# A change to a kernel

A Trainium2 kernel in raw Bass. Each change is traced through the code before it is run; then its result is given, and at the end why.

## The inputs

The reference program's inputs, by name, type and shape:

~~~text
x: float32 [8, 112, 512]
ctx_2048: float32 [8, 375, 512]
mask_BxS2_ik0: int32 [8, 375]
L0_xattn_ln1_w: float32 [512]
L0_xattn_ln1_b: float32 [512]
L0_xattn_ln2_w: float32 [512]
L0_xattn_ln2_b: float32 [512]
L0_xattn_maa_x: float32 [512]
L0_xattn_maa_w1: float32 [512, 160]
L0_xattn_maa_w2: float32 [5, 32, 512]
L0_xattn_maa_stack: float32 [5, 512]
L0_xattn_time_decay: float32 [512]
L0_xattn_decay_w1: float32 [512, 64]
L0_xattn_decay_w2: float32 [64, 512]
L0_xattn_faaaa: float32 [32, 16]
L0_xattn_Wr: float32 [512, 512]
L0_xattn_Wk: float32 [512, 512]
L0_xattn_Wv: float32 [512, 512]
L0_xattn_Wg: float32 [512, 512]
L0_xattn_Wo: float32 [512, 512]
L0_xattn_gn_w: float32 [512]
L0_xattn_gn_b: float32 [512]
L0_xattn_ffn_maa_k: float32 [512]
L0_xattn_ffn_maa_r: float32 [512]
L0_xattn_ffn_Wk: float32 [512, 512]
L0_xattn_ffn_Wr: float32 [512, 512]
L0_xattn_ffn_Wv: float32 [512, 512]
L1_xattn_ln1_scale: float32 [512]
L1_xattn_ln1_offset: float32 [512]
L1_xattn_wq1: float32 [512, 2048]
L1_xattn_bq1: float32 [2048]
L1_xattn_wk1: float32 [512, 2048]
L1_xattn_bk1: float32 [2048]
L1_xattn_wv1: float32 [512, 2048]
L1_xattn_bv1: float32 [2048]
L1_xattn_wo1: float32 [2048, 512]
L1_xattn_bo1: float32 [512]
L1_xattn_bias_k1: float32 [1, 1, 16, 128]
L1_xattn_bias_v1: float32 [1, 1, 16, 128]
L1_xattn_ln2_scale: float32 [512]
L1_xattn_ln2_offset: float32 [512]
L1_xattn_wq2: float32 [512, 2048]
L1_xattn_bq2: float32 [2048]
L1_xattn_wk2: float32 [512, 2048]
L1_xattn_bk2: float32 [2048]
L1_xattn_wv2: float32 [512, 2048]
L1_xattn_bv2: float32 [2048]
L1_xattn_wo2: float32 [2048, 512]
L1_xattn_bo2: float32 [512]
L1_xattn_bias_k2: float32 [1, 1, 16, 128]
L1_xattn_bias_v2: float32 [1, 1, 16, 128]
L1_xattn_ln_mlp_scale: float32 [512]
L1_xattn_ln_mlp_offset: float32 [512]
L1_xattn_w_fc1: float32 [512, 2048]
L1_xattn_b_fc1: float32 [2048]
L1_xattn_w_fc2: float32 [2048, 512]
L1_xattn_b_fc2: float32 [512]
L2_xattn_q_w: float32 [512, 512]
L2_xattn_q_b: float32 [512]
L2_xattn_kv_w: float32 [512, 1024]
L2_xattn_kv_b: float32 [1024]
L2_xattn_out_w: float32 [512, 512]
L2_xattn_out_b: float32 [512]
L2_xattn_postnorm_w: float32 [512]
L2_xattn_mlp_w1: float32 [512, 2048]
L2_xattn_mlp_b1: float32 [2048]
L2_xattn_mlp_w2: float32 [2048, 512]
L2_xattn_mlp_b2: float32 [512]
L3_xattn_w_q: float32 [512, 512]
L3_xattn_w_k: float32 [512, 512]
L3_xattn_w_v: float32 [512, 512]
L3_xattn_w_o: float32 [512, 512]
L3_xattn_alpha: float32 []
~~~

## The kernel

This version passes the check below. Parts that the changes do not touch are left out, as marked.

~~~python
from contextlib import ExitStack
import numpy as np
import concourse.bass as bass
from concourse import mybir
F32 = mybir.dt.float32
F32R = mybir.dt.float32r
I32 = mybir.dt.int32
ACT = mybir.ActivationFunctionType
ALU = mybir.AluOpType
AX = mybir.AxisListType
P = 128
B, T, D = 8, 112, 512
S = 375
SP = S + 1
C = D // P
NT = B * T
HALF = NT // 2
HB = B // 2
H0, S0 = 32, 16
HK, G = 4, 4
# ... lines 21 to 25 left out
SCALE1 = 128.0 ** -0.5
# ... lines 27 to 51 left out
def build(nc, x_in, ctx_in, ctxT_in, prev_in, s0_in, mask_in, w_in, vec_in, rows_in, bv_in,
# ... lines 53 to 57 left out
    class Engine:
        def __init__(self, eng, name):
            self.eng, self.sem, self.count, self.seen = eng, sem(name), 0, {}
        def wait(self, *tokens):
            for token in tokens:
                if token is None:
                    continue
                if isinstance(token, list):
                    self.wait(*token)
                    continue
                s, n = token
                if self.seen.get(s.name, 0) < n:
                    self.eng.wait_ge(s, n)
                    self.seen[s.name] = n
        def done(self, instruction):
            self.count += 1
            instruction.then_inc(self.sem, 1)
            return (self.sem, self.count)
        def last(self):
            return (self.sem, self.count) if self.count else None
    pe = Engine(nc.tensor, "pe_done")
# ... lines 79 to 85 left out
        def start(self, dst, src, *after):
            sp.wait((self.sem, self.count) if self.count else None, *after)
            sp.eng.dma_start(dst, src).then_inc(self.sem, 16)
            self.count += 16
            return (self.sem, self.count)
# ... lines 91 to 103 left out
    X = sb("residual", [T, B, D])
    Hh = sb("act_hi", [P, C, NT], F32R)
    Hl = sb("act_lo", [P, C, NT], F32R)
# ... lines 107 to 109 left out
    mv = sb("mean_var", [T, HB, 2])
    rstd = sb("rstd", [T, HB, 2])
    minus_half = sb("minus_half", [T, HB])
    Z = sb("normalised", [T, D])
    row = sb("bias_row", [T, D])
    bank = [stack.enter_context(nc.psum_tensor(f"bank{i}", [P, 512], F32)) for i in range(8)]
    def V(name, i, n=P):
        return vec[0:n, VEC_AT[name][0] + i:VEC_AT[name][0] + i + 1]
    class Ring:
        def __init__(self, banks):
            self.banks, self.free, self.at = banks, {b: None for b in banks}, 0
        def take(self):
            i = self.banks[self.at % len(self.banks)]
            self.at += 1
            pe.wait(self.free[i])
            return i
# ... lines 126 to 146 left out
    def feed_weights():
        n = w_state["split"]
        if n == len(ORDER) or n >= NSLOT and (n - NSLOT) not in w_free:
            return
        slot, free = n % NSLOT, w_free.get(n - NSLOT)
        act.wait(w_state["loaded"], free)
        his, los = [], []
        for c in range(0, C, 2):
            his.append(act.done(nc.scalar.copy(Wh[:, slot, c:c + 2, :], Wraw[:, c:c + 2, :])))
        pool.wait(w_state["loaded"], free)
        for i, c in enumerate(range(0, C, 2)):
            pool.wait(his[i])
            los.append(pool.done(nc.gpsimd.tensor_tensor(
                Wl[:, slot, c:c + 2, :], Wraw[:, c:c + 2, :], Wh[:, slot, c:c + 2, :].bitcast(F32),
                ALU.subtract)))
        w_ready[n] = his + los
        w_state["raw_free"] = his + los
        w_state["split"] += 1
        stage_next_weight()
    w_state["use"] = 0
    class Weight:
# ... lines 168 to 172 left out
        def need(self):
            while w_state["split"] <= self.n:
                feed_weights()
            pe.wait(w_ready[self.n])
        def block(self, c, a, n):
            return Wh[:, self.slot, c, a:a + n], Wl[:, self.slot, c, a:a + n]
        def give_up(self):
            w_free[self.n] = [pe.last()]
    def mm3(dst, left, right, first, last):
        nc.tensor.matmul(dst, left[0], right[0], start=first, stop=False)
        nc.tensor.matmul(dst, left[0], right[1], start=False, stop=False)
        return nc.tensor.matmul(dst, left[1], right[0], start=False, stop=last)
    def split_psum(src, hi, lo, ready, free=(), bias=None):
        act.wait(ready, *free)
        if bias is None:
            t_hi = act.done(nc.scalar.copy(hi, src))
        else:
            t_hi = act.done(nc.scalar.activation(hi, src, ACT.Identity, bias=bias))
        dve.wait(ready, t_hi, *free)
        if bias is None:
            t_lo = dve.done(nc.vector.tensor_tensor(lo, src, hi.bitcast(F32), ALU.subtract))
        else:
            t_lo = dve.done(nc.vector.scalar_tensor_tensor(
                out=lo, in0=src, scalar=bias, in1=hi.bitcast(F32), op0=ALU.add, op1=ALU.subtract))
        return [t_hi, t_lo]
    def split_sbuf(src, hi, lo, ready, free=()):
        act.wait(ready, *free)
        t_hi = act.done(nc.scalar.copy(hi, src))
        pool.wait(ready, t_hi, *free)
        t_lo = pool.done(nc.gpsimd.tensor_tensor(lo, src, hi.bitcast(F32), ALU.subtract))
        return [t_hi, t_lo]
    def inverse_root(n, src, eps, ready):
        dve.wait(ready)
        t = dve.done(nc.vector.tensor_scalar(rstd[:, 0:n, 1], src, eps, None, ALU.add))
        pool.wait(t)
        return pool.done(nc.gpsimd.tensor_tensor(rstd[:, 0:n, 0], rstd[:, 0:n, 1], minus_half[:, 0:n], ALU.pow))
    def moments(srcs, ready):
        for k, src in enumerate(srcs):
            dve.wait(ready[k])
            t = dve.done(nc.vector.bn_stats(stats[:, k, :], src))
        for k, src in enumerate(srcs):
            dve.wait(t)
            t = dve.done(nc.vector.bn_aggr(mv[:, k, :], stats[:, k, :]))
        return inverse_root(len(srcs), mv[:, 0:len(srcs), 1], 1e-5, t)
    def turn(ring, z, ready):
        i = ring.take()
        pe.wait(ready)
        for c in range(C):
            m = nc.tensor.transpose(bank[i][:, c * T:(c + 1) * T], z[:, c * P:(c + 1) * P], ident[0:T, 0:T])
        return i, pe.done(m)
    z_read = [None]
    def normalised_turn(ring, src, k, t_root):
        dve.wait(t_root, z_read[0])
# ... lines 226 to 237 stand in the diff
                ts.append(act.done(nc.scalar.activation(at, at, ACT.Identity, scale=V(scale, c), bias=V(offset, c))))
            cols = slice(b * T, (b + 1) * T)
# ... lines 240 to 248 stand in the diff
    phase.append(ExitStack())
    stack.enter_context(phase[-1])
    ring = Ring([0, 1, 2, 3, 4, 5])
    y_banks = [6, 7]
    xn = sb("xn", [P, C, HB, T + 1])
    sx = sb("sx", [P, C, HB, T])
    tmp = sb("tmp", [P, 2, HB, T + 1])
    mx = sb("mx", [P, 2, HB, T])
    x5 = sb("x5", [P, 2, HB, T])
# ... lines 258 to 267 left out
    s0 = sb("s0", [P, C, S0, B])
# ... lines 269 to 277 left out
    AB = [ab2[:, 0], ab2[:, 1], tmp[:, 0], tmp[:, 1]]
    YB = [yb2[:, 0], yb2[:, 1], x5[:, 0], x5[:, 1]]
    NB = 4
    c0 = sem("const0")
    n = 0
    for dst, src in ((prev[:], prev_in), (maa_w1[:], maa_w1_in), (maa_w2[:], maa_w2_in[0:P]),
                     (maa_w24[:], maa_w2_in[P:P + 32]), (dec_w1[:], dec_w1_in), (dec_w2[:], dec_w2_in),
                     (heads[:], heads_in), (place[:], place_in), (pick_in[:], pick_in_dram), (s0[:], s0_in)):
        nc.sync.dma_start(dst, src).then_inc(c0, 16)
        n += 16
    consts0 = (c0, n)
# ... lines 289 to 293 left out
    Xs = [([Hh[:, c, k * HALF:(k + 1) * HALF] for c in range(C)], [Hl[:, c, k * HALF:(k + 1) * HALF] for c in range(C)])
# ... lines 295 to 298 left out
    scratch = {"tmp": [None, None], "x5": [None, None], "mx": [None, None]}
    t_prep = {}
    def prepare(half):
        b0 = half * HB
        t_xn, t_sx = [], []
        got = t_prep[half] = {"xn": t_xn, "sx": t_sx}
        def first():
            got["root"] = moments([X[:, b0 + k, :] for k in range(HB)], [constants] * HB)
        def norm(k):
            i, t, _ = normalised_turn(ring, X[:, b0 + k, :], k, got["root"])
            act.wait(t, last_mix)
            ts = [act.done(nc.scalar.activation(xn[:, c, k, 1:T + 1], bank[i][:, c * T:(c + 1) * T], ACT.Identity,
                                                scale=V("ln1_w", c), bias=V("ln1_b", c))) for c in range(C)]
            ring.free[i] = ts
            t_xn.extend(ts)
        def shift():
            act.wait(consts0, last_mix)
            t_xn.append(act.done(nc.scalar.copy(xn[:, :, :, 0], prev[:, 1, :, b0:b0 + HB])))
            pool.wait(t_xn, last_mix)
            for c in range(C):
                t_sx.append(pool.done(nc.gpsimd.tensor_tensor(sx[:, c], xn[:, c, :, 0:T], xn[:, c, :, 1:T + 1],
                                                              ALU.subtract)))
        def low_rank():
            i1, i2 = ring.take(), ring.take()
            pe.wait(consts0)
            for c in range(C):
                dve.wait(t_xn, t_sx[c], scratch["mx"][c % 2])
                t = dve.done(nc.vector.scalar_tensor_tensor(out=mx[:, c % 2], in0=sx[:, c], scalar=V("maa_x", c),
                                                            in1=xn[:, c, :, 1:T + 1], op0=ALU.mult, op1=ALU.add))
                pe.wait(t)
                nc.tensor.matmul(bank[i1][:, 0:HALF], maa_w1[:, c, 0:P], flat(mx[:, c % 2]), start=c == 0, stop=c == C - 1)
                scratch["mx"][c % 2] = pe.done(nc.tensor.matmul(
                    bank[i2][0:32, 0:HALF], maa_w1[:, c, P:160], flat(mx[:, c % 2]), start=c == 0, stop=c == C - 1))
            act.wait(scratch["mx"][1], last_mix)
            got["th"] = [act.done(nc.scalar.activation(th[:], bank[i1][:, 0:HALF], ACT.Tanh)),
                         act.done(nc.scalar.activation(th4[:], bank[i2][0:32, 0:HALF], ACT.Tanh))]
            ring.free[i1] = ring.free[i2] = got["th"]
        return [first, lambda: norm(0), lambda: norm(1), lambda: norm(2), lambda: norm(3), shift, low_rank]
    def mixed(half, j, k):
        got = t_prep[half]
        out_t = []
        pe.wait(got["th"])
        for c in range(C):
            i = ring.take()
            if j < 4:
                left, right = maa_w2[32 * j:32 * j + 32, c * P:(c + 1) * P], th[32 * j:32 * j + 32, :]
            else:
                left, right = maa_w24[:, c * P:(c + 1) * P], th4[:]
            t = pe.done(nc.tensor.matmul(bank[i][:, 0:HALF], left, right, start=True, stop=True))
            s = c % 2
            dve.wait(t, scratch["tmp"][s], got["sx"])
            t = dve.done(nc.vector.scalar_tensor_tensor(
# ... lines 351 to 358 stand in the diff
            out_t.append(ts)
        return out_t
    def project_block(weight, o, k, t_in):
        i = ring.take()
        for c in range(C):
            pe.wait(t_in[c])
            m = mm3(bank[i][:, 0:HALF], weight.block(c, o * P, P), (Xs[k][0][c], Xs[k][1][c]), c == 0, c == C - 1)
        xs_read[k] = t = pe.done(m)
        return i, t
    first_steps = prepare(0)
    first_steps[0]()
    feed_weights()
    for f in first_steps[1:]:
        f()
    dve.wait(consts0)
# ... lines 374 to 380 stand in the diff
        b0 = half * HB
        t_in1 = mixed(half, 1, 0)
        feed_weights()
        t_in0 = mixed(half, 0, 1)
        i = ring.take()
        for c in range(C):
            pe.wait(t_in1[c])
            nc.tensor.matmul(bank[i][0:64, 0:HALF], dec_w1[:, c, :], Xs[0][0][c].bitcast(F32), start=c == 0, stop=False)
# ... lines 389 to 391 left out
        ring.free[i] = t_thd = act.done(nc.scalar.activation(thd[:], bank[i][0:64, 0:HALF], ACT.Tanh))
        t_in3 = mixed(half, 3, 0)
        feed_weights()
        pe.wait(t_thd)
        t_w = []
        for c in range(C):
            i = ring.take()
# ... lines 399 to 401 left out
            ring.free[i] = t = act.done(nc.scalar.activation(
                inner, by_batch(bank[i][:, 0:HALF]), ACT.Exp, bias=V("time_decay", c)))
            act.wait(t)
            t_w.append(act.done(nc.scalar.activation(inner, inner, ACT.Exp, scale=-1.0)))
        t_k, t_r, t_v = [], [], []
        wk = Weight("k")
        wk.need()
        for o in range(C):
            i, t = project_block(wk, o, 1, t_in0)
            act.wait(t)
            ring.free[i] = t = act.done(nc.scalar.copy(flat(kT[:, o]), bank[i][:, 0:HALF]))
            t_k.append(t)
        wk.give_up()
        feed_weights()
# ... lines 416 to 418 left out
        for o in range(C):
            i, t = project_block(wr, o, 0, t_in3)
            act.wait(t)
            ring.free[i] = t = act.done(nc.scalar.copy(flat(rT[:, o]), bank[i][:, 0:HALF]))
            t_r.append(t)
        wr.give_up()
        feed_weights()
        wv = Weight("v")
        wv.need()
        for o in range(C):
# ... lines 429 to 431 left out
            t_v.append(ts)
        wv.give_up()
        feed_weights()
        t_in4 = mixed(half, 4, 1)
        last_mix = [pool.last(), pe.last(), dve.last()]
        t_att = []
        for o in range(C):
            s = o % 2
            dve.wait(t_k[o], t_r[o], t_v[o], scratch["tmp"][s], scratch["x5"][s], att_read)
# ... lines 441 to 444 left out
            scratch["tmp"][s] = t = pe.done(nc.tensor.matmul(bank[i][:, 0:HALF], heads[:], tmp[:, s, :, 0:T], start=True, stop=True))
            dve.wait(t)
            t1 = dve.done(nc.vector.tensor_tensor(flat(att[:, o]), bank[i][:, 0:HALF], vh[o].bitcast(F32), ALU.mult))
            ring.free[i] = t2 = dve.done(nc.vector.tensor_tensor(flat(x5[:, s]), bank[i][:, 0:HALF], vl[o].bitcast(F32), ALU.mult))
            dve.wait(t1, t2)
            t_att.append(dve.done(nc.vector.tensor_tensor(flat(att[:, o]), flat(att[:, o]), flat(x5[:, s]), ALU.add)))
            scratch["x5"][s] = t_att[-1]
        ab_free[2:4], yb_free[2:4] = scratch["tmp"], scratch["x5"]
# ... lines 453 to 456 left out
        steps = [(o, d) for o in range(C) for d in range(S0)]
        picked = {}
        var_read = [None, None]
        def spread(n):
            if n < len(steps):
                o, d = steps[n]
                i = pick_ring.take()
                pe.wait(t_v[o], t_pick_made)
                nc.tensor.matmul(bank[i][:, 0:HALF], pick[:, d, :], vh[o], start=True, stop=False)
                picked[n] = i, pe.done(nc.tensor.matmul(bank[i][:, 0:HALF], pick[:, d, :], vl[o], start=False, stop=True))
        def sum_rows(n, t):
            o, d = steps[n]
# ... lines 469 to 472 left out
            yb_free[n % NB] = t = pe.done(nc.tensor.matmul(
                bank[j][:, 0:HALF], place[:, S0 - 1 - d:S0 - 1 - d + P], flat(YB[n % NB]),
                start=d == 0, stop=d == S0 - 1))
            if d == S0 - 1:
                dve.wait(t, t_att[o])
                ring.free[j] = t_att[o] = dve.done(nc.vector.tensor_tensor(
                    flat(att[:, o]), bank[j][:, 0:HALF], flat(att[:, o]), ALU.add))
# ... lines 480 to 484 left out
        def centre(o):
            i = ring.take()
# ... lines 487 to 489 left out
            ring.free[i] = t_c[o] = dve.done(nc.vector.scalar_tensor_tensor(
                out=flat(att[:, o]), in0=bank[i][:, 0:HALF], scalar=-1.0 / S0, in1=flat(att[:, o]),
                op0=ALU.mult, op1=ALU.add))
        def variance(o):
            s = o % 2
            pool.wait(t_c[o], scratch["mx"][s])
            t = pool.done(nc.gpsimd.tensor_tensor(flat(mx[:, s]), flat(att[:, o]), flat(att[:, o]), ALU.mult))
            i = ring.take()
            pe.wait(t)
            scratch["mx"][s] = t = pe.done(nc.tensor.matmul(bank[i][:, 0:HALF], heads[:], flat(mx[:, s]), start=True, stop=True))
            dve.wait(t, t_y_of[o])
            ring.free[i] = t_c[o] = dve.done(nc.vector.tensor_scalar(flat(rT[:, o]), bank[i][:, 0:HALF], 1.0 / S0, 1e-5,
                                                                     ALU.mult, ALU.add))
        prep = prepare(1) if half == 0 else []
        ahead, lag = 3, 2
# ... lines 505 to 522 stand in the diff
            sums.append((n, t))
            if len(sums) > lag:
                sum_rows(*sums.pop(0))
            if o > 0 and d == 4:
                gate(o - 1)
            if o > 0 and d == 7:
                centre(o - 1)
            if o > 0 and d == 10:
                variance(o - 1)
            if prep and d in (2, 12):
                prep.pop(0)()
            if n in (20, 40):
                feed_weights()
        for x in sums:
            sum_rows(*x)
        ring.banks = [0, 1, 2, 3, 4, 5]
        gate(C - 1)
        wg.give_up()
        centre(C - 1)
        variance(C - 1)
        scratch["tmp"], scratch["x5"] = ab_free[2:4], yb_free[2:4]
# ... lines 544 to 546 left out
        t_root = []
        for o in range(C):
            act.wait(t_c[o])
            t_root.append(act.done(nc.scalar.activation(flat(rT[:, o]), flat(rT[:, o]), ACT.Sqrt)))
        for o in range(C):
            dve.wait(t_root[o])
            t = dve.done(nc.vector.reciprocal(flat(rT[:, o]), flat(rT[:, o])))
            dve.wait(t)
            t = dve.done(nc.vector.scalar_tensor_tensor(out=flat(att[:, o]), in0=flat(att[:, o]), scalar=V("gn_w", o),
                                                        in1=flat(rT[:, o]), op0=ALU.mult, op1=ALU.mult))
            dve.wait(t, t_g[o])
            t = dve.done(nc.vector.scalar_tensor_tensor(out=flat(att[:, o]), in0=flat(att[:, o]), scalar=V("gn_b", o),
                                                        in1=flat(kT[:, o]), op0=ALU.add, op1=ALU.mult))
            t_gn.append(split_sbuf(flat(att[:, o]), Xs[0][0][o], Xs[0][1][o], t, [pe.last()]))
        att_read = t_gn
        wo = Weight("o")
        wo.need()
        for i4 in range(HB):
            i = ring.take()
            for c in range(C):
                pe.wait(t_gn[c])
                m = mm3(bank[i][0:T, :], (Xs[0][0][c][:, i4 * T:(i4 + 1) * T], Xs[0][1][c][:, i4 * T:(i4 + 1) * T]),
                        wo.block(c, 0, D), c == 0, c == C - 1)
            xs_read[0] = t = pe.done(m)
            dve.wait(t)
            ring.free[i] = dve.done(nc.vector.tensor_tensor(X[:, b0 + i4, :], bank[i][0:T, :], X[:, b0 + i4, :], ALU.add))
        wo.give_up()
        feed_weights()
    new_phase()
    ring = Ring(list(range(8)))
    xn = sb("xn1", [P, C, B, T + 1])
# ... lines 578 to 586 left out
    t_row = load_row("bo1")
    t_xn, t_sx = {}, {}
    act.wait(t_prev)
    t_p = act.done(nc.scalar.copy(xn[:, :, :, 0], prev[:, 0, :, :]))
    xm_free = [None, None]
    n_xm = 0
    def ffn_norm(half):
        bs = range(half * HB, half * HB + HB)
        t_root = moments([X[:, b, :] for b in bs], [None] * HB)
        ts = [t_p]
        for k, b in enumerate(bs):
            i, t, _ = normalised_turn(ring, X[:, b, :], k, t_root)
            act.wait(t)
            for c in range(C):
                ring.free[i] = t = act.done(nc.scalar.activation(
                    xn[:, c, b, 1:T + 1], bank[i][:, c * T:(c + 1) * T], ACT.Identity, scale=V("ln2_w", c),
                    bias=V("ln2_b", c)))
# ... lines 604 to 610 left out
    def ffn_mix(name, half, hi, lo):
        nonlocal n_xm
        ts = []
        for c in range(C):
            s = n_xm % 2
            n_xm += 1
            bs = slice(half * HB, half * HB + HB)
            dve.wait(t_sx[half, c], t_xn[half], xm_free[s])
            t = dve.done(nc.vector.scalar_tensor_tensor(out=xm[:, s], in0=sx[:, c, bs], scalar=V(name, c),
                                                        in1=xn[:, c, bs, 1:T + 1], op0=ALU.mult, op1=ALU.add))
            cols = slice(half * HALF, (half + 1) * HALF)
            xm_free[s] = split_sbuf(flat(xm[:, s]), hi[:, c, cols], lo[:, c, cols], t)
            ts.append(xm_free[s])
# ... lines 624 to 630 left out
    def receptance(half, t_in):
        wr.need()
        for b in range(half * HB, half * HB + HB):
            i = ring.take()
            for c in range(C):
                pe.wait(t_in[c])
                m = mm3(bank[i][0:T, :], (kh[:, c, b * T:(b + 1) * T], kl[:, c, b * T:(b + 1) * T]), wr.block(c, 0, D),
# ... lines 638 to 641 left out
        return pe.last()
    def ffn_keys(half, kh_free):
        nonlocal n_xm
        wk.need()
        cols = slice(half * HALF, (half + 1) * HALF)
        for o in range(C):
            i = ring.take()
            for c in range(C):
                pe.wait(t_km[half][c])
                m = mm3(bank[i][:, 0:HALF], wk.block(c, o * P, P), (Hh[:, c, cols], Hl[:, c, cols]), c == 0, c == C - 1)
# ... lines 652 to 657 left out
            t = dve.done(nc.vector.tensor_tensor(flat(xm[:, s]), flat(xm[:, s]), flat(xm[:, s]), ALU.mult))
            t_kk[half, o] = xm_free[s] = split_sbuf(flat(xm[:, s]), kh[:, o, cols], kl[:, o, cols], t, [kh_free])
    ffn_norm(0)
    t_r0 = ffn_mix("ffn_maa_r", 0, kh, kl)
    t_km[0] = ffn_mix("ffn_maa_k", 0, Hh, Hl)
# ... lines 663 to 665 left out
    t_km[1] = ffn_mix("ffn_maa_k", 1, Hh, Hl)
    feed_weights()
    ffn_keys(0, r0_read)
    r1_read = receptance(1, t_r1)
    wr.give_up()
    ffn_keys(1, r1_read)
    wk.give_up()
    wv.need()
    ft = [None, None]
# ... lines 675 to 680 stand in the diff
            pe.wait(t_kk[b // HB, c])
            m = mm3(bank[i][0:T, :], (kh[:, c, b * T:(b + 1) * T], kl[:, c, b * T:(b + 1) * T]), wv.block(c, 0, D),
                    c == 0, c == C - 1)
        t = pe.done(m)
        dve.wait(t, t_rr[b], ft[b % 2])
# ... lines 686 to 697 stand in the diff
    cxl = sb("ctx_lo", [P, 2, C, SP], F32R)
    qg = sb("q_group", [P, HK, NT])
    qh = sb("q_hi", [P, HK, T], F32R)
    ql = sb("q_lo", [P, HK, T], F32R)
    Kh = sb("K_hi", [P, HK, SP], F32R)
    Kl = sb("K_lo", [P, HK, SP], F32R)
    Vt = sb("V", [P, 3, D])
    Pm = sb("probs", [T, HK, SP])
    PT = sb("probs_T", [P, HK, 3, T])
    oh = sb("o_hi", [P, HK, T], F32R)
    ol = sb("o_lo", [P, HK, T], F32R)
    bv = sb("v_bias", [P, 2, D])
    mxs = sb("max", [T, HK])
    nb = sb("minus_max", [T, HK])
    ssum = sb("sum", [T, HK])
    rsum = sb("inv_sum", [T, HK])
    ctx_stream = Stream("ctx_loaded")
    bv_stream = Stream("bv_loaded")
    units = [(layer, g, b) for layer in (1, 2) for g in range(G) for b in range(B)]
# ... lines 717 to 723 left out
    def split_ctx(n):
        if n < len(units):
            s = n % 2
            ts = []
            for c in range(0, C, 2):
                ts += split_sbuf(ctx_raw[:, c:c + 2, :], cxh[:, s, c:c + 2, :], cxl[:, s, c:c + 2, :],
                                 ctx_loaded[0], [cx_free[s]])
            cx_ready[s] = ctx_raw_free[0] = ts
# ... lines 732 to 739 stand in the diff
        t_pt = []
        def transposes(h):
            i = work.take()
            pe.wait(t_p[h])
            for j, (k0, kn) in enumerate(KTILES):
                m = nc.tensor.transpose(bank[i][0:kn, j * T:(j + 1) * T], Pm[:, h, k0:k0 + kn], ident[0:T, 0:T])
            t = pe.done(m)
            e, f = (act, nc.scalar.copy) if h % 2 else (dve, nc.vector.tensor_copy)
            e.wait(t, free["PT"])
            work.free[i] = t2 = e.done(f(PT[:, h].rearrange("p j t -> p (j t)"), bank[i][:, 0:3 * T]))
            t_pt.append(t2)
            if h == HK - 1:
                free["P"] = t
        def values():
            i = work.take()
            pe.wait(t_pt, t_vs)
            for h in range(HK):
                for j, (k0, kn) in enumerate(KTILES):
# ... lines 758 to 760 left out
            free["V"] = free["PT"] = t
            ts = split_psum(bank[i][:, 0:HK * T], oh[:].rearrange("p h t -> p (h t)"),
                            ol[:].rearrange("p h t -> p (h t)"), t, [free["o"]])
            work.free[i] = ts
            u["t_o"] = ts
        def outputs():
            i = work.take()
            wo_block.need()
            pe.wait(u["t_o"])
            for h in range(HK):
                m = mm3(bank[i][0:T, :], (oh[:, h, :], ol[:, h, :]), wo_block.block(h, 0, D), h == 0, h == HK - 1)
            free["o"] = t = pe.done(m)
            dve.wait(t, t_x[b])
# ... lines 774 to 786 stand in the diff
            wk = Weight(f"k{layer}_{g}")
            wv = Weight(f"v{layer}_{g}")
# ... lines 789 to 829 stand in the diff
                pe.wait(cxr)
                t_ks = []
                for h in range(HK):
                    i = work.take()
                    for c in range(C):
                        m = mm3(bank[i][:, 0:SP], wk.block(c, h * P, P), (cxh[:, s, c, :], cxl[:, s, c, :]),
                                c == 0, c == C - 1)
                    t = pe.done(m)
                    ts = split_psum(bank[i][:, 0:S], Kh[:, h, 0:S], Kl[:, h, 0:S], t, [free["K"]],
# ... lines 839 to 850 stand in the diff
                    for c in range(C):
# ... lines 852 to 871 stand in the diff
                                    True, True))
                    dve.wait(t)
# ... lines 874 to 900 stand in the diff
        Gl = sb(f"g_lo_{tag}", [P, C, NT], F32R)
        gf_free = [None, None]
        gh_free = [None, None]
        n = 0
        for g in range(4):
            w1 = Weight(f"m{tag}a_{g}")
            w2 = Weight(f"m{tag}b_{g}")
            w1.need()
            t_g = {}
            for half in range(2):
                cols = slice(half * HALF, (half + 1) * HALF)
                pe.wait(t_h[half * HB:half * HB + HB])
                for o in range(C):
                    i = ring.take()
                    for c in range(C):
                        m = mm3(bank[i][:, 0:HALF], w1.block(c, o * P, P), (Hh[:, c, cols], Hl[:, c, cols]),
# ... lines 917 to 921 left out
                    ring.free[i] = t = act.done(nc.scalar.activation(Gf[:, s], bank[i][:, 0:HALF], func,
                                                                     bias=V(bias, g * C + o)))
                    t_g[half, o] = gf_free[s] = split_sbuf(Gf[:, s], Gh[:, o, cols], Gl[:, o, cols], t, [gh_free[half]])
                if half == 0:
                    feed_weights()
            w1.give_up()
            w2.need()
            for b in range(B):
                i = ring.take()
                for o in range(C):
                    pe.wait(t_g[b // HB, o])
                    m = mm3(bank[i][0:T, :], (Gh[:, o, b * T:(b + 1) * T], Gl[:, o, b * T:(b + 1) * T]),
                            w2.block(o, 0, D), o == 0, o == C - 1)
                t = pe.done(m)
                gh_free[b // HB] = t
                dve.wait(t, t_x[b])
                ring.free[i] = t_x[b] = dve.done(nc.vector.tensor_tensor(X[:, b, :], bank[i][0:T, :], X[:, b, :], ALU.add))
                if b == HB:
                    feed_weights()
            w2.give_up()
        return t_x
    new_phase()
    ring = Ring(list(range(8)))
    t_h = [normed[b][0] for b in range(B)]
    mlp("1", "b_fc1", ACT.Gelu, t_h, [normed[b][1] for b in range(B)])
    new_phase()
    ring = Ring([0, 1, 2, 3])
    ctx_raw = sb("ctx_raw2", [P, C, SP])
    q2 = sb("q2", [P, C, NT])
    qh = sb("q2_hi", [P, C, T], F32R)
    ql = sb("q2_lo", [P, C, T], F32R)
# ... lines 953 to 963 left out
    mxs = sb("max2", [T, H2])
    nb = sb("minus_max2", [T, H2])
    ssum = sb("sum2", [T, 2, H2])
    rsum = sb("inv_sum2", [T, H2])
# ... lines 968 to 976 left out
    for b in range(B):
        i, t = turn(ring, X[:, b, :], None)
        cols = slice(b * T, (b + 1) * T)
        ts = split_psum(bank[i][:, 0:C * T].rearrange("p (c t) -> p c t", c=C), Hh[:, :, cols], Hl[:, :, cols], t)
        ring.free[i] = ts
        t_h.append(ts)
    def project2(weight, half, bias, dst, free):
        cols = slice(half * HALF, (half + 1) * HALF)
        pe.wait(t_h[half * HB:half * HB + HB])
        ts = []
# ... lines 987 to 995 left out
    wq = Weight("p_q")
    wq.need()
    t_q = []
    for half in range(2):
# ... lines 1000 to 1002 left out
    wk, wv, wo = Weight("p_k"), Weight("p_v"), Weight("p_o")
# ... lines 1004 to 1025 left out
    def keys(b, o):
# ... lines 1027 to 1031 left out
        ring.free[i] = t_ks[o] = split_psum(bank[i][:, 0:SP], Kh[:, o, 0:SP], Kl[:, o, 0:SP], t, [key_read[o]],
                                            bias=V("k2_b", o))
# ... lines 1034 to 1039 left out
    def values(b, j):
        nonlocal cx_free
        k0, kn = KTILES2[j]
        cols = slice(b * T, (b + 1) * T)
# ... lines 1044 to 1051 left out
        ring.free[i] = t_vs[b % 2, j] = e.done(f(Vt[0:kn, b % 2, j, :], bank[i][0:kn, :]))
    def queries(b):
        nonlocal t_qs, t_mask, t_mask_in
        t_qs = split_sbuf(q2[:, :, b * T:(b + 1) * T], qh[:], ql[:], t_q, key_read)
        dve.wait(t_mask_in, logits_read)
        t_mask = dve.done(nc.vector.tensor_scalar(mask[:, 0:SP], mask_i[:], 0.0, GAP, ALU.is_equal, ALU.mult))
        if b + 1 < B:
            t_mask_in = mask_stream.start(mask_i[:], mask_in[b + 1], t_mask)
    t_e = [None] * 4
    def logits(b, o):
        pe.wait(t_qs, t_ks[o], t_klat_split)
        t_m = []
# ... lines 1064 to 1074 left out
        dve.wait(t_m)
        t = dve.done(nc.vector.tensor_scalar(nb[:, 4 * o:4 * o + 4], mxs[:, 4 * o:4 * o + 4], -SCALE2, None, ALU.mult))
        act.wait(t)
        for k in range(4):
            h = 4 * o + k
            t_e[k] = act.done(nc.scalar.activation(Pm[:, k, :], Pm[:, k, :], ACT.Exp, bias=nb[:, h:h + 1],
                                                   scale=SCALE2, accum_out=ssum[:, b % 2, h:h + 1]))
    o_bank = {}
    def block(b, o):
        nonlocal n_head
        later = []
        def transposes(k):
            nonlocal n_head
            s = n_head % NPT
            n_head += 1
            i = ring.take()
            pe.wait(t_e[k])
            for j, (k0, kn) in enumerate(KTILES2):
                m = nc.tensor.transpose(bank[i][0:kn, j * T:(j + 1) * T], Pm[:, k, k0:k0 + kn], ident[0:T, 0:T])
            prob_read[k] = t = pe.done(m)
            act.wait(t, pt_read[s])
            ring.free[i] = t = act.done(nc.scalar.copy(PT[:, s].rearrange("p j t -> p (j t)"), bank[i][:, 0:4 * T]))
            later.append((k, s, t))
        def product():
            k, s, t = later.pop(0)
            h = 4 * o + k
            pe.wait(t, [t_vs[b % 2, j] for j in range(4)])
            for j, (k0, kn) in enumerate(KTILES2):
                m = nc.tensor.matmul(bank[o_bank[b]][0:T, h * D2:(h + 1) * D2], PT[0:kn, s, j, :],
                                     Vt[0:kn, b % 2, j, h * D2:(h + 1) * D2], start=j == 0, stop=j == 3)
            pt_read[s] = value_read[b % 2] = pe.done(m)
        if o == 0:
            o_bank[b] = ring.take()
            ring.banks = [i for i in ring.banks if i != o_bank[b]]
        transposes(0)
        transposes(1)
        for k in range(2, 4):
            transposes(k)
            product()
        product()
        product()
    def divide(b):
        i = o_bank[b]
        dve.wait(act.last(), value_read[b % 2], a_read)
# ... lines 1119 to 1123 left out
        ring.free[i] = t
        ring.banks = ring.banks + [i]
        return t
    late = {}
    def turn_attended(b):
        cols = slice(b * T, (b + 1) * T)
        i, t = turn(ring, A[:], late["A"])
        act.wait(t, value_proj[b])
        ts = [act.done(nc.scalar.activation(Hh[:, c, cols], bank[i][:, c * T:(c + 1) * T], ACT.Identity,
                                            bias=V("v2_b", c))) for c in range(C)]
        dve.wait(ts)
        ts = ts + [dve.done(nc.vector.scalar_tensor_tensor(
            out=Hl[:, c, cols], in0=bank[i][:, c * T:(c + 1) * T], scalar=V("v2_b", c),
            in1=Hh[:, c, cols].bitcast(F32), op0=ALU.add, op1=ALU.subtract)) for c in range(C)]
        ring.free[i] = ts
        late["AT"], late["A_turned"] = ts, t
    def project_out(b):
        nonlocal a_read
        cols = slice(b * T, (b + 1) * T)
# ... lines 1143 to 1149 left out
        ring.free[i] = t = dve.done(nc.vector.tensor_tensor(A[:], bank[i][0:T, :], o_row[:], ALU.add))
# ... lines 1151 to 1162 left out
    def turn_normed(b):
        nonlocal a_read
        cols = slice(b * T, (b + 1) * T)
        i, t = turn(ring, A[:], late["A"])
        a_read = t
        ts = []
        act.wait(t)
        for c in range(C):
            ts.append(act.done(nc.scalar.activation(q2[:, c, cols], bank[i][:, c * T:(c + 1) * T], ACT.Copy,
                                                    scale=V("post_w", c))))
        ring.free[i] = ts
# ... lines 1174 to 1231 left out
    ring = Ring(list(range(8)))
    t_row = load_row("mlp_b2")
    dve.wait(t_row)
    t_x = [dve.done(nc.vector.tensor_tensor(X[:, b, :], X[:, b, :], row[:], ALU.add)) for b in range(B)]
    mlp("2", "mlp_b1", ACT.Gelu_apprx_tanh, t_h2, t_x)
    new_phase()
    ring = Ring(list(range(8)))
# ... lines 1239 to 1247 left out
    mxs = sb("max3", [T, B])
    nb = sb("minus_max3", [T, B])
    ssum = sb("sum3", [T, B])
    rsum = sb("inv_sum3", [T, B])
# ... lines 1252 to 1265 left out
    for b in range(B):
        i, t = turn(ring, X[:, b, :], None)
        cols = slice(b * T, (b + 1) * T)
        ts = split_psum(bank[i][:, 0:C * T].rearrange("p (c t) -> p c t", c=C), Hh[:, :, cols], Hl[:, :, cols], t)
        ring.free[i] = ts
        t_h.append(ts)
    def project3(w, src, dst, ready, free=()):
        w.need()
        out_t = []
        for half in range(2):
            cols = slice(half * HALF, (half + 1) * HALF)
            pe.wait(ready[half])
# ... lines 1278 to 1290 left out
    wq, wk, wv, wo = (Weight(name) for name in ("e_q", "e_k", "e_v", "e_o"))
    t_q = project3(wq, Hs, Qs, [t_h[0:HB], t_h[HB:B]])
    wq_read = pe.last()
    t_qk = project3(wk, Qs, Rs, t_q)
    h_free = pe.last()
# ... lines 1296 to 1308 left out
    def scores(b):
        s, cols = b % 2, slice(b * T, (b + 1) * T)
# ... lines 1311 to 1321 left out
        ring.free[i] = t_exp[b] = t = act.done(nc.scalar.activation(
            Pm[:, s, 0:S], bank[i][0:T, 0:S], ACT.Exp, bias=nb[:, b:b + 1], scale=SCALE3, accum_out=ssum[:, b:b + 1]))
# ... lines 1324 to 1334 left out
        ring.free[i] = t_pt = dve.done(nc.vector.tensor_copy(PT[:, s].rearrange("p j t -> p (j t)"), bank[i][:, 0:3 * T]))
# ... lines 1336 to 1347 left out
        ring.free[i] = t_a[b] = dve.done(nc.vector.tensor_scalar(A[:, s, :], bank[i][0:T, :], rsum[:, b:b + 1], None, ALU.mult))
    def gathered_turn(b):
        s, cols = b % 2, slice(b * T, (b + 1) * T)
        i, a_read[s] = turn(ring, A[:, s, :], t_a[b])
        ring.free[i] = t_pc[b] = split_psum(bank[i][:, 0:C * T].rearrange("p (c t) -> p c t", c=C), Hh[:, :, cols],
                                            Hl[:, :, cols], a_read[s], [h_free])
# ... lines 1354 to 1380 left out
        ring.free[i] = t = dve.done(nc.vector.scalar_tensor_tensor(
            out=O[s][:], in0=bank[i][0:T, :], scalar=V("alpha", 0, T), in1=X[:, b, :], op0=ALU.mult, op1=ALU.add))
# ... lines 1383 to 1392 left out
def kernel(**inputs):
# ... lines 1394 to 1405 left out
    s0 = ctx[:, 2:2 + S0].reshape(B, C, 8, S0, S0).transpose(2, 3, 1, 4, 0).reshape(P, C, S0, B)
# ... lines 1407 to 1415 left out
        for layer in (1, 2):
# ... lines 1417 to 1438 left out
    for layer in (1, 2):
# ... lines 1440 to 1456 left out
    for name, a in arrays.items():
        a = np.ascontiguousarray(a)
        feeds[f"in_{name}"] = a
        args.append(nc.dram_tensor(f"in_{name}", a.shape, mybir.dt.from_np(a.dtype), kind="ExternalInput").ap())
    args.append(nc.dram_tensor("out_y", (B, T, D), F32, kind="ExternalOutput").ap())
# ... lines 1462 to 1464 left out
~~~

## The check

Each version is built for the chip and then run in the instruction-level simulator with its race detector on. The run must end, and the outputs must be finite and agree with the reference within bounds. A version can fail by a data race, a semaphore race, a deadlock, NaN or inf, wrong values, a read of memory that it has not written, or a refusal by the build. The simulator fills memory that was never written with NaN and refuses most reads of bytes that still belong to an earlier tile.

## Change 1, to the kernel above

~~~diff
--- before.py
+++ after.py
@@ -226,12 +226,19 @@
         t = dve.done(nc.vector.tensor_scalar(Z[:], src, mv[:, k, 0:1], rstd[:, k, 0:1], ALU.subtract, ALU.mult))
         i, z_read[0] = turn(ring, Z[:], t)
         return i, z_read[0], t
-    def norm_split(ring, bs, scale, offset, ready, h_free, t_row):
-        t_root = moments([X[:, b, :] for b in bs], ready)
-        out_t = {}
-        for k, b in enumerate(bs):
-            i, t_turn, t_z = normalised_turn(ring, X[:, b, :], k, t_root)
-            act.wait(t_turn)
+    def norm_steps(ring, b, scale, offset, ready, h_free, t_row, out):
+        got = {}
+        def start():
+            t = moments([X[:, b, :]], [ready()])
+            dve.wait(t, z_read[0])
+            got["z"] = dve.done(nc.vector.tensor_scalar(Z[:], X[:, b, :], mv[:, 0, 0:1], rstd[:, 0, 0:1],
+                                                        ALU.subtract, ALU.mult))
+            dve.wait(t_row, got["z"])
+            got["x"] = dve.done(nc.vector.tensor_tensor(X[:, b, :], X[:, b, :], row[:], ALU.add))
+        def finish():
+            i, t = turn(ring, Z[:], got["z"])
+            z_read[0] = t
+            act.wait(t)
             ts = []
             for c in range(C):
                 at = bank[i][:, c * T:(c + 1) * T]
@@ -240,9 +247,8 @@
             ts = split_psum(bank[i][:, 0:C * T].rearrange("p (c t) -> p c t", c=C), Hh[:, :, cols], Hl[:, :, cols],
                             ts, [h_free])
             ring.free[i] = ts
-            dve.wait(t_row, t_z)
-            out_t[b] = ts, dve.done(nc.vector.tensor_tensor(X[:, b, :], X[:, b, :], row[:], ALU.add))
-        return out_t
+            out[b] = ts, got["x"]
+        return [start, finish]
     row_stream = Stream("row_loaded")
     def load_row(name, *after):
         return row_stream.start(row[:], rows_in[ROWS.index(name)], *after)
@@ -351,8 +357,8 @@
                 out=tmp[:, s, :, 0:T], in0=by_batch(bank[i][:, 0:HALF]), scalar=V(f"maa_{j}", c),
                 in1=sx[:, c], op0=ALU.add, op1=ALU.mult))
             ring.free[i] = t
-            pool.wait(t, scratch["x5"][s], got["xn"])
-            t = pool.done(nc.gpsimd.tensor_tensor(x5[:, s], tmp[:, s, :, 0:T], xn[:, c, :, 1:T + 1], ALU.add))
+            dve.wait(t, scratch["x5"][s], got["xn"])
+            t = dve.done(nc.vector.tensor_tensor(x5[:, s], tmp[:, s, :, 0:T], xn[:, c, :, 1:T + 1], ALU.add))
             scratch["tmp"][s] = t
             ts = split_sbuf(flat(x5[:, s]), Xs[k][0][c], Xs[k][1][c], t, [xs_read[k]])
             scratch["x5"][s] = ts
@@ -374,7 +380,7 @@
     t_pick_made = [dve.done(nc.vector.tensor_scalar(pick[:, d, :], heads[:], pick_in[:, d:d + 1], None, ALU.mult))
                    for d in range(S0)]
     t_w0 = dve.done(nc.vector.memset(wT[:, :, :, 0:1], 0.0))
-    pool.wait(consts0)
+    act.wait(consts0)
     ab_free, yb_free = [None] * NB, [None] * NB
     att_read = None
     for half in range(2):
@@ -505,18 +511,25 @@
         pick_ring = Ring([0, 1, 2, 3])
         pick_ring.free = ring.free
         ring.banks = [4, 5]
+        t_init = {}
+        def initial(n):
+            if n < len(steps):
+                o, d = steps[n]
+                act.wait(ab_free[n % NB])
+                t_init[n] = act.done(nc.scalar.copy(AB[n % NB][:, :, 0], s0[:, o, d, b0:b0 + HB]))
         for n in range(ahead):
             spread(n)
+            if n < 2:
+                initial(n)
         for n, (o, d) in enumerate(steps):
             s = n % NB
             spread(n + ahead)
             i, t = picked.pop(n)
-            pool.wait(ab_free[s])
-            t_init = pool.done(nc.gpsimd.tensor_copy(AB[s][:, :, 0], s0[:, o, d, b0:b0 + HB]))
+            initial(n + 2)
             dve.wait(t, ab_free[s], t_k[o])
             ring.free[i] = t_kv_of[o] = t = dve.done(nc.vector.tensor_tensor(
                 AB[s][:, :, 1:T + 1], by_batch(bank[i][:, 0:HALF]), kT[:, o], ALU.mult))
-            dve.wait(t, t_init, t_w[o])
+            dve.wait(t, t_init.pop(n), t_w[o])
             t = dve.done(nc.vector.tensor_tensor_scan(flat(AB[s]), flat(wT[:, o]), flat(AB[s]), 0.0, ALU.mult, ALU.add))
             pool.wait(t, yb_free[s], t_r[o])
             ab_free[s] = t_y_of[o] = t = pool.done(nc.gpsimd.tensor_tensor(YB[s], AB[s][:, :, 0:T], rT[:, o], ALU.mult))
@@ -675,6 +688,7 @@
     t_x = [None] * B
     h_read = pe.last()
     normed = {}
+    lag_steps = []
     for b in range(B):
         i = ring.take()
         for c in range(C):
@@ -686,12 +700,15 @@
         ring.free[i] = t = dve.done(nc.vector.tensor_tensor(f_tmp[:, b % 2, :], bank[i][0:T, :], rr[:, b, :], ALU.mult))
         pool.wait(t)
         t_x[b] = ft[b % 2] = pool.done(nc.gpsimd.tensor_tensor(X[:, b, :], f_tmp[:, b % 2, :], X[:, b, :], ALU.add))
-        if b >= 2:
-            normed |= norm_split(ring, [b - 2], "a1_s", "a1_o", [t_x[b - 2]], h_read, t_row)
+        if b >= 1:
+            lag_steps += norm_steps(ring, b - 1, "a1_s", "a1_o", lambda b=b: t_x[b - 1], h_read, t_row, normed)
+        for _ in range(1 if b == 1 else 2):
+            if lag_steps:
+                lag_steps.pop(0)()
         if b % 3 == 0:
             feed_weights()
     wv.give_up()
-    normed |= norm_split(ring, [B - 2, B - 1], "a1_s", "a1_o", t_x[B - 2:B], h_read, t_row)
+    lag_steps.pop(0)()
     new_phase()
     ctx_raw = sb("ctx_raw", [P, C, SP])
     cxh = sb("ctx_hi", [P, 2, C, SP], F32R)
@@ -732,8 +749,8 @@
             load_ctx(n + 1)
     split_ctx(0)
     work = Ring([0, 1, 2, 3])
+    last_tail = [], norm_steps(work, B - 1, "a1_s", "a1_o", lambda: t_x[B - 1], h_read, t_row, normed)
     t_logit_free = [None] * HK
-    t_x = [None] * B
     free = {"K": None, "V": None, "P": None, "PT": None, "o": None, "q": None, "bv": None, "qg": None}
     def tail(u):
         t_p, t_vs, wo_block, b = u["t_p"], u["t_v"], u["wo"], u["b"]
@@ -774,13 +791,23 @@
             work.free[i] = t_x[b] = dve.done(nc.vector.tensor_tensor(X[:, b, :], bank[i][0:T, :], X[:, b, :], ALU.add))
             if b == B - 1:
                 wo_block.give_up()
-        def norm():
-            bs = [b - 1] if b < B - 1 else [b - 1, b]
-            normed.update(norm_split(work, bs, *u["norm"], [t_x[k] for k in bs], u["h_read"], u["t_row"]))
-        return [lambda: transposes(0), lambda: transposes(1), lambda: transposes(2), lambda: transposes(3),
-                values, outputs] + ([norm] if u["norm"] and b > 0 else [])
+        parts = [[], [lambda: transposes(0)], [lambda: transposes(1)], [lambda: transposes(2), lambda: transposes(3)]]
+        rest = [values, outputs]
+        if u["norm"] and b > 0:
+            start, finish = norm_steps(work, b - 1, *u["norm"], lambda: t_x[b - 1], h_read[(b - 1) // HB], u["t_row"], normed)
+            parts[0].append(start)
+            parts[2].append(finish)
+        if u["norm"] and b == B - 1:
+            rest += norm_steps(work, b, *u["norm"], lambda: t_x[b], h_read[b // HB], u["t_row"], normed)
+        return parts, rest
+    def run_part(u):
+        for f in u[0].pop(0) if u[0] else []:
+            f()
+    def run_rest(u):
+        if u[1]:
+            u[1].pop(0)()
     n_unit = 0
-    last_tail = []
+    h_read = [None, None]
     for layer in (1, 2):
         for g in range(G):
             wq = Weight(f"q{layer}_{g}")
@@ -789,41 +816,35 @@
             wo = Weight(f"o{layer}_{g}")
             t_bv = bv_stream.start(bv[:], bv_in[(layer - 1) * G + g], free["bv"])
             wq.need()
-            t_q = []
-            for half in range(2):
-                if half == 1:
-                    while last_tail:
-                        last_tail.pop(0)()
-                for h in range(HK):
-                    cols = slice(half * HALF, (half + 1) * HALF)
-                    i = work.take()
-                    pe.wait([normed[b][0] for b in range(half * HB, half * HB + HB)])
-                    for c in range(C):
-                        m = mm3(bank[i][:, 0:HALF], wq.block(c, h * P, P), (Hh[:, c, cols], Hl[:, c, cols]),
-                                c == 0, c == C - 1)
-                    t = pe.done(m)
-                    act.wait(t, free["qg"])
-                    work.free[i] = t = act.done(nc.scalar.activation(qg[:, h, cols], bank[i][:, 0:HALF], ACT.Identity,
-                                                                     bias=V(f"bq{layer}", g * HK + h)))
-                    t_q.append(t)
-                    for _ in range(2):
-                        if last_tail:
-                            last_tail.pop(0)()
-            wq.give_up()
-            h_read = pe.last()
-            if g == 0:
-                t_x = [normed[b][1] for b in range(B)]
-                t_row = load_row("bo2" if layer == 1 else "b_fc2", t_x)
+            t_q = [[], []]
+            def queries(half, h):
+                cols = slice(half * HALF, (half + 1) * HALF)
+                i = work.take()
+                pe.wait([normed[b][0] for b in range(half * HB, half * HB + HB)])
+                for c in range(C):
+                    m = mm3(bank[i][:, 0:HALF], wq.block(c, h * P, P), (Hh[:, c, cols], Hl[:, c, cols]),
+                            c == 0, c == C - 1)
+                h_read[half] = t = pe.done(m)
+                act.wait(t, free["qg"])
+                work.free[i] = t = act.done(nc.scalar.activation(qg[:, h, cols], bank[i][:, 0:HALF], ACT.Identity,
+                                                                 bias=V(f"bq{layer}", g * HK + h)))
+                t_q[half].append(t)
+            for h in range(HK):
+                queries(0, h)
+                for _ in range((0, 3, 1, 0)[h]):
+                    run_part(last_tail)
+                if h == 3:
+                    run_rest(last_tail)
+            feed_weights()
             bk0 = VEC_AT[f"bias_k{layer}"][0] + g * HK
             learned = vec[:, bk0:bk0 + HK]
             t_lk = split_sbuf(learned, Kh[:, :, S], Kl[:, :, S], None, [free["K"]])
             for b in range(B):
                 s = n_unit % 2
                 cxr = cx_ready[s]
-                steps = last_tail
-                u = {"b": b, "wo": wo, "t_v": [], "t_p": [], "h_read": h_read, "t_row": t_row,
+                u = {"b": b, "wo": wo, "t_v": [], "t_p": [], "t_row": t_row,
                      "norm": None if g < G - 1 else ("a2_s", "a2_o") if layer == 1 else ("am_s", "am_o")}
-                t_qs = split_sbuf(qg[:, :, b * T:(b + 1) * T], qh[:], ql[:], t_q, [free["q"]])
+                t_qs = split_sbuf(qg[:, :, b * T:(b + 1) * T], qh[:], ql[:], t_q[b // HB], [free["q"]])
                 if b == B - 1:
                     free["qg"] = t_qs
                 wk.need()
@@ -839,12 +860,17 @@
                                     bias=V(f"bk{layer}", g * HK + h))
                     work.free[i] = ts
                     t_ks.append(ts)
-                    if h >= 1 and steps:
-                        steps.pop(0)()
-                        if h >= 3:
-                            steps.pop(0)()
+                    run_part(last_tail)
+                    if b == 0 and h:
+                        run_rest(last_tail)
+                    if h == 0:
+                        split_ctx(n_unit + 1)
                 if b == B - 1:
                     wk.give_up()
+                if b < HB:
+                    queries(1, b)
+                if b == HB - 1:
+                    wq.give_up()
                 wv.need()
                 for j, (k0, kn) in enumerate(KTILES):
                     i = work.take()
@@ -852,20 +878,20 @@
                         m = mm3(bank[i][0:kn, :], (cxh[:, s, c, k0:k0 + kn], cxl[:, s, c, k0:k0 + kn]),
                                 wv.block(c, 0, D), c == 0, c == C - 1)
                     t = pe.done(m)
-                    if steps and j == 0:
-                        steps.pop(0)()
+                    if j == 0:
+                        run_rest(last_tail)
                     dve.wait(t, t_bv, free["V"])
                     work.free[i] = t = dve.done(nc.vector.tensor_tensor(Vt[0:kn, j, :], bank[i][0:kn, :],
                                                                         bv[0:kn, j // 2, :], ALU.add))
                     u["t_v"].append(t)
-                    if steps and j >= 1:
-                        steps.pop(0)()
+                    if j >= 1:
+                        run_rest(last_tail)
                 cx_free[s] = pe.last()
                 free["bv"] = dve.last()
                 if b == B - 1:
                     wv.give_up()
                 pe.wait(t_qs, t_lk)
-                t_e, t_m = [], []
+                t_m = []
                 for h in range(HK):
                     pe.wait(t_ks[h], t_logit_free[h])
                     t = pe.done(mm3(bank[4 + h][0:T, 0:SP], (qh[:, h, :], ql[:, h, :]), (Kh[:, h, :], Kl[:, h, :]),
@@ -874,27 +900,28 @@
                     t_m.append(dve.done(nc.vector.tensor_reduce(mxs[:, h:h + 1], bank[4 + h][0:T, 0:SP], AX.X, ALU.max)))
                 free["K"] = free["q"] = pe.last()
                 n_unit += 1
-                split_ctx(n_unit)
-                dve.wait(t_m)
-                t = dve.done(nc.vector.tensor_scalar(nb[:], mxs[:], -SCALE1, None, ALU.mult))
-                act.wait(t, free["P"])
                 for h in range(HK):
+                    dve.wait(t_m[h])
+                    t = dve.done(nc.vector.tensor_scalar(nb[:, h:h + 1], mxs[:, h:h + 1], -SCALE1, None, ALU.mult))
+                    act.wait(t, free["P"])
                     t_logit_free[h] = t = act.done(nc.scalar.activation(
                         Pm[:, h, :], bank[4 + h][0:T, 0:SP], ACT.Exp, bias=nb[:, h:h + 1], scale=SCALE1,
                         accum_out=ssum[:, h:h + 1]))
-                    t_e.append(t)
-                dve.wait(t_e)
-                t = dve.done(nc.vector.reciprocal(rsum[:], ssum[:]))
-                pool.wait(t)
                 for h in range(HK):
+                    dve.wait(t_logit_free[h])
+                    t = dve.done(nc.vector.reciprocal(rsum[:, h:h + 1], ssum[:, h:h + 1]))
+                    pool.wait(t)
                     u["t_p"].append(pool.done(nc.gpsimd.tensor_scalar(Pm[:, h, :], Pm[:, h, :], rsum[:, h:h + 1], 1.0,
                                                                       ALU.mult, ALU.mult)))
-                while steps:
-                    steps.pop(0)()
                 last_tail = tail(u)
+                if g == 0 and b == 0:
+                    t_x = [normed[k][1] for k in range(B)]
+                    t_row = load_row("bo2" if layer == 1 else "b_fc2", t_x)
                 feed_weights()
-    for f in last_tail:
-        f()
+    for _ in range(4):
+        run_part(last_tail)
+    while last_tail[1]:
+        run_rest(last_tail)
     def mlp(tag, bias, func, t_h, t_x):
         Gf = sb(f"g_{tag}", [P, 2, HALF])
         Gh = sb(f"g_hi_{tag}", [P, C, NT], F32R)
~~~

### Trace

1. The hunks in order.
 - `norm_split` becomes `norm_steps` (`start`, `finish`). It touches `stats[:,0]`, `mv[:,0]`, `rstd[:,0]`, `Z`, `row`, `X`, `Hh`/`Hl` and one ring bank.
 - `mixed`: the `x5` add moves from Pool to Vector.
 - `pool.wait(consts0)` becomes `act.wait(consts0)`.
 - The `AB` initial column is copied by Activation, two steps ahead.
 - FFN loop: norms run through `lag_steps`, and batch 7 is deferred into the attention phase.
 - Attention: `tail` returns `(parts, rest)`, `h_read` is kept per half, and `queries(1, b)` runs inside units 0..3.
 - `split_ctx` moves to K head 0. `nb` and `rsum` are made per head. Draining and `t_x`/`t_row` renewal change.

2. `norm_steps`: can `Z` or the statistics be overwritten too early? `start` waits for `z_read[0]`, which `finish` sets, so pairs must not interleave. The row add waits for `got["z"]`, hence after the last Vector read of `X`. `rstd[:,0,0]` is rewritten by Pool after waiting for a later Vector token, past the previous `Z` write that read it. Vector rewrites `rstd[:,0,1]` after having waited for the Pool power. The Trainium skill gives Vector a strict FIFO queue, with a wait needed for read-after-write; `inverse_root`, the aggregate and the row add have those waits. The statistics are safe if pairs stay whole.

3. FFN order. b=0: nothing. b=1: adds batch 0, runs start0. b=2: finish0, start1. b=5: finish3, start4. b=7: finish5, start6. After the loop, `lag_steps.pop(0)()` runs finish6. Pairs stay whole. `lambda b=b: t_x[b - 1]` binds b, and that entry is already set. Batch 7 goes into `last_tail = [], norm_steps(...)`, a tuple. `h_read` is passed as the FFN token before `h_read = [None, None]`. The old `t_x = [None] * B` is removed, so `t_x[7]` still holds the Pool token. `X`, `Z`, `mv`, `row`, `Hh` and `Hl` are declared before the phases, so `new_phase()` does not take them away.

4. `mixed`: Vector waits for `t` (its own `tmp` write), `scratch["x5"][s]` and `got["xn"]`. The reader `split_sbuf` waits for the new `t`. Next `tmp` write waits for the same token. `xn` now has a Vector reader; its rewrite waits for `last_mix`, which contains `dve.last()`. All operands are SBUF with shape `[P, HB, T]`. Closed.

5. Initial column: does the early copy hit a live slot? Prologue: initial(0) and initial(1) use slots 0 and 1. Trip n=0 issues initial(2): slot 2 is `tmp[:,0]`, with `ab_free[2]` from `scratch["tmp"]`, the PE read. Trip n=10 issues initial(12), slot 0; `ab_free[0]` is the Pool multiply of step 8, the last reader of that slot. Trip 61 issues initial(63); trips 62 and 63 issue none. The copy touches column 0 and the Vector write touches columns 1..T, so they are disjoint. The scan waits for `t_init.pop(n)`. In half 1 `ab_free[0:2]` carries the tokens of half 0. `s0` is covered by `act.wait(consts0)`. The one printed Pool read of those constants was the removed `s0` copy. Lines 480-484 are left out.

6. Are all tail steps run before `last_tail = tail(u)`? Units 1..7: four `run_part` calls in K (h=0..3), then `run_rest` at j=0, 1, 2. Rest holds `values` and `outputs`, two items. The tail of batch 7 runs in the next group: after h=1 three parts (start6; T0; T1 with finish6), after h=2 T2 and T3, after h=3 `values`. K of unit 0 at h=1, 2, 3 then runs `outputs`, start7, finish7. In the first group start7 runs after h=3 and finish7 at K h=1. The last tail is drained by the ending loops. Closed. Parts precede exp, so `free["P"]` is current. `values` at j=0 sets `free["V"]` before the `Vt` write waits for it. That V loop holds one bank while `values` takes the next of four.

7. `queries(1, 0)` runs after K of unit 0 and reads batches 4..7. `normed[7]` was renewed at K h=3, one step earlier in emission. `queries(0, h)` needs batches 0..3, renewed in units 2..5 of the previous g=3. So no stale norm is used. `t_q[1]` is full after unit 3, and unit 4 is its first reader. `qg` writes wait for `free["qg"]`, the split of the last batch.

8. `Hh` rewriting at g=3: the tail of batch 1 is built at the end of unit 1 and takes `h_read[0]`, set by `queries(0, 3)`. Batch 4 is normed by tail 5, built after `queries(1, 3)`, so `h_read[1]` is current. Batch 0 finishes in unit 2 while `queries(1, 2)` reads only half 1 columns. Disjoint.

9. `t_x` and `t_row`: at g=0, b=0 they are renewed after the old tail, including start7, has run. The outputs of unit 0 look up `t_x` at run time and get the new tokens. `load_row` waits for all eight row adds, so `row` is not overwritten under a reader. The tails of g=3 take the new `t_row`.

10. `split_ctx(n_unit + 1)` in unit n writes slot (n+1)%2, last read in unit n-1. `cx_free[s]` was set there. It still runs once per unit and loads the following unit, so `ctx_loaded[0]` matches. `cxr` was taken from the other slot.

11. Softmax: exp h waits for `nb[:, h]`, whose write waits for `t_m[h]`. So Vector and Activation are ordered on bank 4+h, as the Trainium skill's page "PSUM — Partial Sum Buffer" requires per bank and quadrant. `rsum[:, h]` is rewritten after exp h, which waited for `free["P"]`. That transpose waited for `t_p[3]`, so Pool had finished its reads of the old `rsum`. Old `ssum` reads precede the same chain. The Pool multiply waits for the reciprocal of its own head. Closed.

12. Weights: `wq` is now held to unit 3, while `wo.need()` comes in unit 1 from the tail of unit 0. Four weights are live. `need` loops on `feed_weights`, which returns if the slot n-`NSLOT` is not given up, so `NSLOT` = 3 would spin the build for ever. With 4, wk, wv and wo take the slots of the previous group; the old `wo` is given up at K h=1 of unit 0, in time. `NSLOT` is on a left-out line. The printed attention buffers leave room for four 16 KiB slots. The printed lines show no failure.

13. Deadlock by tokens: every token waited for belongs to an instruction emitted earlier, the new ones included, so no cycle can form.

14. No fault is found. The riskiest new access is the Activation write of column 0 two steps ahead, closed by `act.wait(ab_free[n % NB])` together with `dve.wait(t, t_init.pop(n), t_w[o])`. The remaining doubt is the unseen slot count, which would end as a hang. The forecast is a pass.

Verdict before the run: it passes the check (chance of passing: 82 in 100).

### Result

The version passed the check.

## Why change 1 passed

A near version failed with a data race:

~~~text
RaceCondition: Single-core race (core 0)
READ(V) without proper synchronization with prior op WRITE(V) which is DVE instruction #1206, but this READ is only synchronized with DVE instructions through #1205.
Prior Instruction I-12654 : DVE TensorTensor wait:S[pe_done]>=903 out=[dt.float32@V_set+512:[[1536, 128], [1, 512]]] in=[dt.float32@bank1_set:[[512, 128], [1, 512]], dt.float32@v_bias_set:[[1024, 128], [1, 512]]] op=AluOpType.add  update:S[dve_done]++1
[cut]
~~~

From that version to this one (the hunks that bear on the fault; 5 others are left out):

~~~diff
--- before.py
+++ after.py
@@ -792,12 +792,19 @@
             if b == B - 1:
                 wo_block.give_up()
-        steps = [lambda: transposes(0), lambda: transposes(1), lambda: transposes(2), lambda: transposes(3),
-                 values, outputs]
+        parts = [[], [lambda: transposes(0)], [lambda: transposes(1)], [lambda: transposes(2), lambda: transposes(3)]]
+        rest = [values, outputs]
         if u["norm"] and b > 0:
             start, finish = norm_steps(work, b - 1, *u["norm"], lambda: t_x[b - 1], h_read[(b - 1) // HB], u["t_row"], normed)
-            steps = [start] + steps[0:2] + [finish] + steps[2:]
+            parts[0].append(start)
+            parts[2].append(finish)
         if u["norm"] and b == B - 1:
-            steps += norm_steps(work, b, *u["norm"], lambda: t_x[b], h_read[b // HB], u["t_row"], normed)
-        return steps
+            rest += norm_steps(work, b, *u["norm"], lambda: t_x[b], h_read[b // HB], u["t_row"], normed)
+        return parts, rest
+    def run_part(u):
+        for f in u[0].pop(0) if u[0] else []:
+            f()
+    def run_rest(u):
+        if u[1]:
+            u[1].pop(0)()
     n_unit = 0
     h_read = [None, None]
@@ -854,8 +861,7 @@
                     work.free[i] = ts
                     t_ks.append(ts)
-                    if h >= 1 and steps:
-                        steps.pop(0)()
-                        if h >= 3:
-                            steps.pop(0)()
+                    run_part(last_tail)
+                    if b == 0 and h:
+                        run_rest(last_tail)
                     if h == 0:
                         split_ctx(n_unit + 1)
@@ -873,12 +879,12 @@
                                 wv.block(c, 0, D), c == 0, c == C - 1)
                     t = pe.done(m)
-                    if steps and j == 0:
-                        steps.pop(0)()
+                    if j == 0:
+                        run_rest(last_tail)
                     dve.wait(t, t_bv, free["V"])
                     work.free[i] = t = dve.done(nc.vector.tensor_tensor(Vt[0:kn, j, :], bank[i][0:kn, :],
                                                                         bv[0:kn, j // 2, :], ALU.add))
                     u["t_v"].append(t)
-                    if steps and j >= 1:
-                        steps.pop(0)()
+                    if j >= 1:
+                        run_rest(last_tail)
                 cx_free[s] = pe.last()
                 free["bv"] = dve.last()
~~~

The change could most easily break on `Vt`, a single buffer. The previous unit's `values` must be emitted before the current unit writes it, because only then does `free["V"]` hold that read. In this version a norm tail keeps `values` first in `rest`. The four K heads empty `parts`, and `if j == 0: run_rest(last_tail)` runs `values` just before `dve.wait(t, t_bv, free["V"])`.

The near version put the norm into one list of eight: start, T0, T1, finish, T2, T3, `values`, `outputs`. K popped 1 + 1 + 2 = 4, j=0 popped T2, and j=1 popped T3 after its write. `values` came only after the j=2 write, so all three new writes waited on a stale `free["V"]`, and `values` then read the new unit's data with old tokens. The message fits: the prior write is at `V_set+512`, which is j=1, while the read is covered only through #1205. The reader is likely the matmul in `values`; the message does not print it. Six-step tails were in time, since j=0 popped `values`.

The deciding rule comes from the code: a `free` token protects only readers already emitted.

On a chip. No chip run of this version is shown, and a pass in the simulator leaves that open.

The trace in hindsight. The forecast was right. Step 6 decided it: it places `values` at j=0, where it "sets `free["V"]` before the `Vt` write waits for it". Recounting 4 `run_part` calls, 3 V-loop `run_rest` calls and 2 items in an ordinary `rest` agrees, as do the first-group and batch 7 schedules. Step 12 rested on the left-out `NSLOT`; the pass settles that the build does not spin there. Steps 5 and 10 also leaned on left-out lines: other Pool users of the constants, and the context loading; the simulator reported nothing on either.

To carry over. When deferred steps are popped a fixed number at a time and extra steps are added to the list, recount for the longest list where each reader of a single buffer is emitted against the next write that takes its free token.
